# Set-up of the block-diagonal V operand: context loads, V projection, row replication through TensorE, and the order of VectorE's set-up work

A Trainium2 kernel in raw Bass, reviewed for correctness before it was run.

## The reference

~~~python
import numpy as np
import jax
import jax.numpy as jnp
def _softmax(x, axis=-1):
    return jax.nn.softmax(x, axis=axis)
def _gelu(x):
    return jax.nn.gelu(x, approximate=True)
def _silu(x):
    return jax.nn.silu(x)
def _sigmoid(x):
    return jax.nn.sigmoid(x)
def _layernorm(x, axis=-1, eps=1e-05):
    m = jnp.mean(x, axis=axis, keepdims=True)
    v = jnp.var(x, axis=axis, keepdims=True)
    return (x - m) / jnp.sqrt(v + eps)
def _scatter_add(tgt, idx, src, axis=0):
    return tgt.at[idx].add(src)
def _segment_sum(src, seg, n):
    return jax.ops.segment_sum(src, seg, n)
kernel_name = 'mk_xattn_ffn_d1_seqx_r4_91c804'
def setup_inputs(seed: int=0):
    np.random.seed(seed)
    _w = jnp.asarray
    def _rec_inputs():
        import jax
        import jax.numpy as jnp
        _rk = jax.random.key(seed)
        x = -0.0002928 + 1 * jax.random.normal(jax.random.fold_in(_rk, 1), (4, 1024, 256), jnp.float32)
        _lenS = 1024 - jax.random.randint(jax.random.fold_in(_rk, 7), (4,), 0, max(1, 1024 // 4) + 1, jnp.int32)
        _lenS2 = 77 - jax.random.randint(jax.random.fold_in(_rk, 8), (4,), 0, max(1, 77 // 4) + 1, jnp.int32)
        _ctx_1024P = jax.random.normal(jax.random.fold_in(_rk, 11), (4, 16, 256), jnp.float32)
        _ctx_1024c = jax.random.dirichlet(jax.random.fold_in(_rk, 511), 0.3 * jnp.ones((16,), jnp.float32), (4, 77))
        _ctx_1024t = jnp.einsum('bsk,bkd->bsd', _ctx_1024c, _ctx_1024P)
        _ctx_1024t = _ctx_1024t * jax.lax.rsqrt(jnp.mean(jnp.square(_ctx_1024t)) + 1e-12) * 0.953939
        ctx_1024 = -1.39393e-06 + 0.999914 * (_ctx_1024t + 0.3 * jax.random.normal(jax.random.fold_in(_rk, 611), (4, 77, 256), jnp.float32))
        _validS = jnp.arange(1024)[None, :] < _lenS[:, None]
        _validS2 = jnp.arange(77)[None, :] < _lenS2[:, None]
        _causal = jnp.tril(jnp.ones((1024, 1024), dtype=bool))
        mask_SxS2_ik0 = jnp.where(jnp.broadcast_to(_validS2[0:1, :], (1024, 77)), 0, 1).astype(jnp.int32)
        return (x, ctx_1024, mask_SxS2_ik0)
    x, ctx_1024, mask_SxS2_ik0 = _rec_inputs()
    def _L0_xattn_setup():
        import jax, jax.numpy as jnp
        import numpy as np
        D_MODEL = 256
        N_HEAD = 16
        B, S = (2, 512)
        key = jax.random.key(seed)
        ks = jax.random.split(key, 12)
        std = 1.0 / np.sqrt(D_MODEL)
        inp = {'q': jax.random.normal(ks[0], (B, S, D_MODEL), jnp.float32), 'k': jax.random.normal(ks[1], (B, S, D_MODEL), jnp.float32), 'v': jax.random.normal(ks[2], (B, S, D_MODEL), jnp.float32), 'mask': jnp.tril(jnp.ones((S, S), jnp.int32)), 'Wq': jax.random.normal(ks[3], (D_MODEL, D_MODEL), jnp.float32) * std, 'bq': jax.random.normal(ks[4], (D_MODEL,), jnp.float32) * std, 'Wk': jax.random.normal(ks[5], (D_MODEL, D_MODEL), jnp.float32) * std, 'bk': jax.random.normal(ks[6], (D_MODEL,), jnp.float32) * std, 'Wv': jax.random.normal(ks[7], (D_MODEL, D_MODEL), jnp.float32) * std, 'bv': jax.random.normal(ks[8], (D_MODEL,), jnp.float32) * std, 'Wo': jax.random.normal(ks[9], (D_MODEL, D_MODEL), jnp.float32) * std, 'bo': jax.random.normal(ks[10], (D_MODEL,), jnp.float32) * std}
        return inp
    _L0_xattn_all = _L0_xattn_setup()
    _L0_xattn_in = {k: v for k, v in _L0_xattn_all.items() if k in ('Wq', 'bq', 'Wk', 'bk', 'Wv', 'bv', 'Wo', 'bo')}
    del _L0_xattn_all
    def _L0_ffn_setup():
        import jax, jax.numpy as jnp
        import numpy as np
        H = 256
        I = 128
        E = 32
        TOP_K = 6
        N_GROUP = 8
        TOPK_GROUP = 4
        SCALE = 2.5
        N_SHARED = 2
        SI = I * N_SHARED
        B, S = (2, 256)
        key = jax.random.key(seed)
        ks = jax.random.split(key, 8)
        x = jax.random.normal(ks[0], (B, S, H), jnp.float32)
        gate_weight = jax.random.normal(ks[1], (E, H), jnp.float32) * 0.02
        e_score_correction_bias = jax.random.normal(ks[2], (E,), jnp.float32) * 0.01
        experts_gate_up = jax.random.normal(ks[3], (E, 2 * I, H), jnp.float32) * 0.02
        experts_down = jax.random.normal(ks[4], (E, H, I), jnp.float32) * 0.02
        shared_gate_w = jax.random.normal(ks[5], (SI, H), jnp.float32) * 0.02
        shared_up_w = jax.random.normal(ks[6], (SI, H), jnp.float32) * 0.02
        shared_down_w = jax.random.normal(ks[7], (H, SI), jnp.float32) * 0.02
        return {'x': x, 'gate_weight': gate_weight, 'e_score_correction_bias': e_score_correction_bias, 'experts_gate_up': experts_gate_up, 'experts_down': experts_down, 'shared_gate_w': shared_gate_w, 'shared_up_w': shared_up_w, 'shared_down_w': shared_down_w}
    _L0_ffn_all = _L0_ffn_setup()
    _L0_ffn_in = {k: v for k, v in _L0_ffn_all.items() if k in ('gate_weight', 'e_score_correction_bias', 'experts_gate_up', 'experts_down', 'shared_gate_w', 'shared_up_w', 'shared_down_w')}
    del _L0_ffn_all
    return {'x': x, 'ctx_1024': ctx_1024, 'mask_SxS2_ik0': mask_SxS2_ik0, 'L0_xattn_Wq': _L0_xattn_in['Wq'], 'L0_xattn_bq': _L0_xattn_in['bq'], 'L0_xattn_Wk': _L0_xattn_in['Wk'], 'L0_xattn_bk': _L0_xattn_in['bk'], 'L0_xattn_Wv': _L0_xattn_in['Wv'], 'L0_xattn_bv': _L0_xattn_in['bv'], 'L0_xattn_Wo': _L0_xattn_in['Wo'], 'L0_xattn_bo': _L0_xattn_in['bo'], 'L0_ffn_gate_weight': _L0_ffn_in['gate_weight'], 'L0_ffn_e_score_correction_bias': _L0_ffn_in['e_score_correction_bias'], 'L0_ffn_experts_gate_up': _L0_ffn_in['experts_gate_up'], 'L0_ffn_experts_down': _L0_ffn_in['experts_down'], 'L0_ffn_shared_gate_w': _L0_ffn_in['shared_gate_w'], 'L0_ffn_shared_up_w': _L0_ffn_in['shared_up_w'], 'L0_ffn_shared_down_w': _L0_ffn_in['shared_down_w']}
def reference(x, ctx_1024, mask_SxS2_ik0, L0_xattn_Wq, L0_xattn_bq, L0_xattn_Wk, L0_xattn_bk, L0_xattn_Wv, L0_xattn_bv, L0_xattn_Wo, L0_xattn_bo, L0_ffn_gate_weight, L0_ffn_e_score_correction_bias, L0_ffn_experts_gate_up, L0_ffn_experts_down, L0_ffn_shared_gate_w, L0_ffn_shared_up_w, L0_ffn_shared_down_w):
    import jax
    import jax.numpy as jnp
    def _L0_xattn_ref(q, k, v, mask, Wq, bq, Wk, bk, Wv, bv, Wo, bo):
        import jax, jax.numpy as jnp
        import numpy as np
        D_MODEL = 256
        N_HEAD = 16
        B, S = (2, 512)
        H = N_HEAD
        b, s, d = q.shape
        dh = d // H
        def split_heads(x, W, bias):
            y = x @ W.T + bias
            return y.reshape(b, -1, H, dh).transpose(2, 0, 1, 3)
        qh = split_heads(q, Wq, bq)
        kh = split_heads(k, Wk, bk)
        vh = split_heads(v, Wv, bv)
        scale = 1.0 / jnp.sqrt(jnp.float32(dh))
        scores = jnp.einsum('hbsd,hbtd->hbst', qh, kh) * scale
        scores = jnp.where(mask == 0, jnp.float32(-1000000000.0), scores)
        attn = jax.nn.softmax(scores, axis=-1)
        out = jnp.einsum('hbst,hbtd->hbsd', attn, vh)
        out = out.transpose(1, 2, 0, 3).reshape(b, s, d)
        return out @ Wo.T + bo
    def _L0_ffn_ref(x, gate_weight, e_score_correction_bias, experts_gate_up, experts_down, shared_gate_w, shared_up_w, shared_down_w):
        import jax, jax.numpy as jnp
        import numpy as np
        H = 256
        I = 128
        E = 32
        TOP_K = 6
        N_GROUP = 8
        TOPK_GROUP = 4
        SCALE = 2.5
        N_SHARED = 2
        SI = I * N_SHARED
        B, S = (2, 256)
        b, s, h = x.shape
        xf = x.reshape(-1, h)
        T = xf.shape[0]
        logits = xf.astype(jnp.float32) @ gate_weight.astype(jnp.float32).T
        scores = jax.nn.sigmoid(logits)
        sfc = scores + e_score_correction_bias[None, :]
        gs = E // N_GROUP
        group_scores = sfc.reshape(T, N_GROUP, gs).max(axis=-1)
        _, gidx = jax.lax.top_k(group_scores, TOPK_GROUP)
        gmask = jnp.zeros((T, N_GROUP), bool).at[jnp.arange(T)[:, None], gidx].set(True)
        smask = jnp.repeat(gmask, gs, axis=1)
        masked = jnp.where(smask, sfc, 0.0)
        _, topk_idx = jax.lax.top_k(masked, TOP_K)
        tw = jnp.take_along_axis(scores, topk_idx, axis=1)
        tw = tw / (tw.sum(-1, keepdims=True) + 1e-20)
        tw = (tw * SCALE).astype(xf.dtype)
        combine = jnp.zeros((T, E), xf.dtype).at[jnp.arange(T)[:, None], topk_idx].add(tw)
        def expert_step(acc, inp):
            gu, dn, c = inp
            g = xf @ gu[:I].T
            u = xf @ gu[I:].T
            o = jax.nn.silu(g) * u @ dn.T
            return (acc + c[:, None] * o, None)
        routed, _ = jax.lax.scan(expert_step, jnp.zeros_like(xf), (experts_gate_up, experts_down, combine.T))
        sh = jax.nn.silu(xf @ shared_gate_w.T) * (xf @ shared_up_w.T)
        shared_out = sh @ shared_down_w.T
        return (routed + shared_out).reshape(b, s, h)
    x = x + _L0_xattn_ref(_layernorm(x, axis=-1), ctx_1024, ctx_1024, mask_SxS2_ik0, L0_xattn_Wq, L0_xattn_bq, L0_xattn_Wk, L0_xattn_bk, L0_xattn_Wv, L0_xattn_bv, L0_xattn_Wo, L0_xattn_bo)
    x = x + _L0_ffn_ref(_layernorm(x, axis=-1), L0_ffn_gate_weight, L0_ffn_e_score_correction_bias, L0_ffn_experts_gate_up, L0_ffn_experts_down, L0_ffn_shared_gate_w, L0_ffn_shared_up_w, L0_ffn_shared_down_w)
    return x
_drawn_inputs = setup_inputs
def setup_inputs(seed=0):
    import zlib
    import numpy as np
    out = dict(_drawn_inputs(seed))
    spreads = {}
    factors = {'L0_xattn_bq': 3.331,
     'L0_xattn_bk': 8.0,
     'L0_ffn_gate_weight': 6.391,
     'L0_ffn_e_score_correction_bias': 8.0,
     'L0_ffn_experts_gate_up': 5.826,
     'L0_ffn_experts_down': 5.798,
     'L0_ffn_shared_gate_w': 4.235,
     'L0_ffn_shared_up_w': 4.153,
     'L0_ffn_shared_down_w': 4.165}
    for name, (base, spread) in spreads.items():
        noise = np.random.default_rng([zlib.crc32(name.encode()), seed]).standard_normal(out[name].shape)
        drawn = base * np.exp(spread * noise) if base else spread * noise
        out[name] = jnp.asarray(drawn.astype(out[name].dtype))
    for name, factor in factors.items():
        out[name] = (out[name] * factor).astype(out[name].dtype)
    return out
~~~

## The kernel before

This version passed the check below.

Parts that the change does not touch are left out, as marked.

~~~python
import concourse.bass as bass
from concourse import mybir
from contextlib import ExitStack
import numpy as np
B, S, D = 4, 1024, 256
C, H, DH = 77, 16, 16
E, I, TOPK = 32, 128, 6
NG, GS, TOPG = 8, 4, 4
SI = 256
P = 128
KT = D // P
NT = B * S // P
SB = S // P
ROUTE_SCALE = 2.5
EPS = 1e-5
HC = H * C
NCH = -(-HC // P)
PV = DH + 1
HCOLS = 4 * C
MASKED = -float(2 ** 60)
ROW = D + E + 1
REGION = B * S + P
PAD_ROW = E * REGION
NTB = -(-((B * S * TOPK + E * (P - 1)) // P) // 16) * 16
R_ACC = 4
RX = 16
W_LOADS = 5 + 4 * KT + 3 + 3
NPR = NTB // 2
ATT = 7 * 2 * D + 3 * NCH * P + 4 * ROW
UA, UB = 4, RX // 2
def chunk_head(c):
    return min(P * c // C, H - 3)
CONST = {}
def _const_layout():
    at = 0
    for name, n in (("ident", P), ("submask", 2), ("vmask", NCH * 3), ("iota", E), ("region", E),
                    ("jtile", 2), ("third", 3), ("half_neg", E), ("tri", P), ("ones", P), ("rep", HCOLS)):
        CONST[name] = (at, at + n)
        at += n
    return at
NCONST = _const_layout()
def constants():
# ... lines 43 to 68 left out
def build(nc, x, mask, wq, wk, wv, wo, bqk, bvo, ctx_t, gate_w, gate_b, egu, edn, sgu, sdn, const_in, ids_in, out):
    fp32, bf16, i32, u32 = mybir.dt.float32, mybir.dt.bfloat16, mybir.dt.int32, mybir.dt.uint32
    ALU, ACT, AX = mybir.AluOpType, mybir.ActivationFunctionType, mybir.AxisListType
    rows = nc.dram_tensor("rows", (PAD_ROW + P, ROW), fp32, kind="Internal").ap()
    acc = [nc.dram_tensor(f"acc{r}", (REGION, D), fp32, kind="Internal").ap() for r in range(R_ACC)]
    with ExitStack() as ctx:
        def sb(name, shape, dt=fp32):
            return ctx.enter_context(nc.sbuf_tensor(name, shape, dt))
        S_ = {}
        def sem(name):
            S_[name] = ctx.enter_context(nc.semaphore(name))
# ... lines 80 to 136 left out
        sched2 = sb("sched2", [P, 4])
        table = sb("table", [1, 4 * P], i32)
        tails = sb("tails", [1, E], i32)
        att = []
        def carve(base, at, shape):
            n = int(np.prod(shape[1:]))
            v = base[:, at:at + n]
            names = "abcd"[:len(shape) - 1]
            if len(shape) > 2:
                v = v.rearrange("p (%s) -> p %s" % (" ".join(names), " ".join(names)),
                                **{k: d for k, d in zip(names[1:], shape[2:])})
            return v, at + n
        wk_sb, at = carve(wdn, 0, [P, KT, D])
        wv_sb, at = carve(wdn, at, [P, KT, D])
        ctxT, at = carve(wdn, at, [P, KT, B * C])
        ctx3, at = carve(wdn, at, [P, KT, B, 3 * C])
        bv_row, at = carve(wdn, at, [P, D])
        gb_row, at = carve(wdn, at, [P, E])
        bo_f, at = carve(wdn, at, [P, D])
        bo_r, at = carve(wdn, at, [P, D])
        bo_s, at = carve(wdn, at, [P, D])
        assert at <= E * D
        maskw = wgu[:, 0:S].bitcast(i32)
        bo_p = wgu[:, S:S + 3 * P]
        at = 0
        for shape in ([P, 2, D],) * 7 + ([P, 2, NCH * P], [P, NCH, P], [P, 4, ROW]):
            v_, at = carve(work, at, shape)
            att.append(v_)
        assert at == ATT
        xn, xnT, qT, o, oT, x1, xn2T, probs, pT, rowb = att
        pTf = pT.rearrange("p a b -> p (a b)")
        xe, at = carve(work, 0, [P, RX, ROW])
        xeT, at = carve(work, at, [P, 2, 2 * D])
        act, at = carve(work, at, [P, 2, 2 * I])
# ... lines 171 to 174 left out
        acc_in, at = carve(wgu, 0, [P, 2 * R_ACC, B * D])
        shg, at = carve(wgu, at, [P, 2, B * P])
        shh, at = carve(wgu, at, [P, 4, B * P])
        outb, at = carve(wgu, at, [P, 2, B * D])
        assert at <= E * KT * 2 * I
        bank = [ctx.enter_context(nc.psum_tensor(f"bank{i}", [P, 512], fp32)) for i in range(4, 8)]
        sc_ps = ctx.enter_context(nc.psum_tensor("sc_ps", [P, 4, 512], fp32))
        xT_ps = bank[0][:, 0:D].rearrange("p (k n) -> p k n", k=KT)
        pT_ps = [bank[1], bank[2], bank[1]]
        oT_ps = bank[3][:, 0:D]
        x2T_ps = xT_ps
        q_ps = bank[2][:, 0:D]
        pv_ps = bank[3][:, 0:H * PV]
        y_ps = bank[0][:, 0:D]
        lg_ps = bank[1][:, 0:E]
        rk_ps = bank[2][:, 0:E]
        ps8 = [sc_ps[:, i, :] for i in range(4)] + [b[:, :] for b in bank]
        for name in ("ld_const ld_w ld_gate ld_egu ld_edn ld_mask cst_b k_ps kbd_ready v_ps vbd_ready gb_ps gb_ready "
                     "bo_parts mask_ready repb_ready pad_ready pool_go probs_zero setup_read wg_free stats1_ready "
                     "mean1_ready norm1_ready tmp_ready var1_ready "
                     "rstd1_ready sel_zero acc_init pad_init "
                     "xn xT_ps xnT q_ps qT scores score_max0 score_max1 score_sub probs pT_ps0 pT_ps1 pT_ps2 pT0 pT1 pT2 pv o_rcp o "
                     "oT_ps oT y_ps x1 stats2 mv2 var2 rstd2 row_id xn2 x2T_ps xn2T logits gate_exp "
                     "gate_add score sfc gmax gtop gidx ghot gsel masked etop eidx ehot sel wsel wsum_e wsum_r row_w "
                     "rank place placek dest selcum "
                     "counts cnt sch_a sch_b sch_c sch_d sch_e sch_ps table tail_rows "
                     "xeT_ps xeT gu_ps act hid hidT_ps hidT ye_ps ye "
                     "sg_ps shg shh sy_ps acc_sum outb out_st").split():
            sem(name)
        ld_x = [sem(f"ld_x{i}") for i in range(SB)]
        x1_st = [sem(f"x1_st{i}") for i in range(2)]
        xn2T_st = [sem(f"xn2T_st{i}") for i in range(2)]
        scat = [sem(f"scat{i}") for i in range(4)]
# ... lines 208 to 230 left out
        def read_out(eng, name, t, ahead):
            n = t + ahead + 1
            if not isinstance(n, int):
                eng.wait_ge(S_[name], n)
            elif n > 0:
                eng.wait_ge(S_[name], min(n, NT))
        def const(name):
            lo, hi = CONST[name]
            return cst[:, lo:hi]
        block = ctx.enter_context(nc.Block())
        TAILS = [0, 14, 28, E]
        def store_tails(eng, q):
            need(eng, "tail_rows", 0)
            with eng.Fori(TAILS[q], TAILS[q + 1]) as e:
                r = eng.value_load(tails[0:1, bass.ds(e, 1)], min_val=0, max_val=PAD_ROW - P)
                eng.dma_start(rows[bass.ds(r, P), :], padrow[:, :]).then_inc(tails_st[q], 16)
        LEAD, LAG = 1, 5
        FIRST, TRIPS = 7, (NT - LEAD - 7) // UA
        LAST = FIRST + UA * TRIPS
        def over_tiles(eng, step):
            def fixed(n):
                def tile(lag):
                    t = n - lag
                    return (t, t % UA, t // B) if 0 <= t < NT else None
                return tile
            for n in range(-LEAD, FIRST):
                step(fixed(n))
            with eng.Fori(0, TRIPS) as k:
                for u in range(UA):
                    def tile(lag, u=u):
                        base = FIRST + u - lag
                        return (k * UA + base, base % UA, k + base // B)
# ... lines 263 to 269 left out
        BFIRST, BTRIPS = UB - 1, (NPR - UB) // UB
        BLAST = BFIRST + UB * BTRIPS
# ... lines 272 to 282 left out
            with eng.Fori(0, BTRIPS) as k:
                for u in range(UB):
                    def tile(lag, u=u):
                        base = BFIRST + u - lag
                        return (k * UB + base, base % UB, k + base // UB)
                    step(tile)
            in_registers.clear()
            for n in range(BLAST, NPR + 2):
                step(fixed(n))
        @block.sync
        def _(sp):
            sp.dma_start(cst[:, :], const_in[:, :]).then_inc(S_["ld_const"], 16)
            for k in range(KT):
                sp.dma_start(ctxT[:, k, :].rearrange("p (b c) -> p b c", b=B),
                             ctx_t[:, k * P:(k + 1) * P, :].rearrange("b p c -> p b c")).then_inc(S_["ld_w"], 16)
                for i in range(3):
                    sp.dma_start(ctx3[:, k, :, i * C:(i + 1) * C],
                                 ctx_t[:, k * P:(k + 1) * P, :].rearrange("b p c -> p b c")).then_inc(S_["ld_w"], 16)
            sp.dma_start(maskw[0:C, :], mask).then_inc(S_["ld_mask"], 16)
            for s in range(SB):
                sp.dma_start(store[:, s * B * D:(s + 1) * B * D].rearrange("p (b d) -> p b d", b=B),
                             x[:, s * P:(s + 1) * P, :].rearrange("b p d -> p b d")).then_inc(ld_x[s], 16)
            need(sp, "wg_free", 0)
            for e0 in range(0, E, 8):
                sp.dma_start(wgu[:, e0 * 512:(e0 + 8) * 512].rearrange("p (e k n) -> p e k n", e=8, k=KT),
                             egu[e0:e0 + 8].rearrange("e (k p) n -> p e k n", p=P)).then_inc(S_["ld_egu"], 16)
            need(sp, "pad_ready", 0)
            for r in range(R_ACC):
                n0 = B * S if r == 0 else 0
                n = (REGION - n0) // P
                sp.dma_start(acc[r][n0:REGION, :].rearrange("(n p) d -> p n d", p=P),
                             padrow[:, 0:D].unsqueeze(1).broadcast_to([P, n, D])).then_inc(S_["acc_init"], 16)
            sp.dma_start(rows[PAD_ROW:PAD_ROW + P, :], padrow[:, :]).then_inc(tails_st[0], 16)
            sp.dma_start(wsgu[:, :, :], sgu.rearrange("(k p) n -> p k n", p=P)).then_inc(S_["ld_egu"], 16)
            sp.dma_start(wsdn[:, :, :], sdn.rearrange("(k p) n -> p k n", p=P)).then_inc(S_["ld_egu"], 16)
            sp.wait_ge(S_["kbd_ready"], 2)
            need(sp, "vbd_ready", 0, B)
            need(sp, "gb_ready", 0)
            sp.wait_ge(S_["bo_parts"], 9)
            for e0 in range(0, E, 8):
                sp.dma_start(wdn[:, e0 * D:(e0 + 8) * D].rearrange("p (e n) -> p e n", e=8),
                             edn[e0:e0 + 8].rearrange("e p n -> p e n")).then_inc(S_["ld_edn"], 16)
            def st_x1(t, m, s):
                need(sp, "x1", t)
                sp.dma_start(acc[0][bass.ds(s * P + (m * S), P), :], x1[:, m % 2, :]).then_inc(x1_st[m % 2], 16)
            def st_xn2T(t, m, s):
                need(sp, "xn2T", t)
                sp.dma_start(store[:, bass.ds(t * D, D)], xn2T[:, m % 2, :]).then_inc(xn2T_st[m % 2], 16)
            def step(tile):
                at_tile(tile, 3, st_x1)
                at_tile(tile, 3, st_xn2T)
            over_tiles(sp, step)
# ... lines 335 to 370 left out
        def _(pool):
            pool.memset(padrow[:, :], 0.0).then_inc(S_["pad_init"], 1)
            pool.memset(probs[:, :, HC:NCH * P], 0.0).then_inc(S_["probs_zero"], 1)
            pool.memset(selcum[:, :], 0.0).then_inc(S_["selcum"], 1)
            pool.wait_ge(S_["ld_const"], 32)
            pool.wait_ge(S_["pad_init"], 1)
            pool.tensor_copy(padrow[:, ROW - 1:ROW].bitcast(i32), ids[:, NT:NT + 1]).then_inc(S_["pad_ready"], 1)
            need(pool, "var1_ready", 0)
            pool.tensor_tensor(rstd1[:, :], tmp1[:, 0, :], const("half_neg"), ALU.pow).then_inc(S_["rstd1_ready"], 1)
            def scatter(t, m, s):
                need(pool, "dest", t)
# ... lines 382 to 402 left out
            def add_rows(m):
                pool.indirect_dma_start(acc[m % R_ACC][:, :],
                                        bass.IndirectOffsetOnAxis(ap=xe[:, m, ROW - 1:ROW].bitcast(u32), axis=0),
                                        ye[:, m % R_ACC, :], None, compute_op=ALU.add).then_inc(acc_add[m % R_ACC], 16)
            for j in range(RX):
                need(pool, "ye", j)
# ... lines 409 to 419 left out
        def _(a):
            a.dma_start(ids[:, :], ids_in[:, :]).then_inc(S_["ld_const"], 16)
            for dst, src in ((wk_sb, wk), (wv_sb, wv), (wq_sb, wq), (wo_sb, wo), (wg_sb, gate_w)):
                a.dma_start(dst[:, :, :], src.rearrange("(k p) n -> p k n", p=P)).then_inc(S_["ld_w"], 16)
            for i in range(3):
                a.dma_start(bo_f[i:i + 1, :], bvo[1:2, :]).then_inc(S_["ld_w"], 16)
            a.dma_start(bias_qk[:, :], bqk).then_inc(S_["ld_w"], 16)
            a.dma_start(bv_row[0:1, :], bvo[0:1, :]).then_inc(S_["ld_w"], 16)
            a.dma_start(gb_row[0:1, :], gate_b.rearrange("(a n) -> a n", a=1)).then_inc(S_["ld_w"], 16)
            need(a, "norm1_ready", 0)
            def norm1(t, m, s):
# ... lines 431 to 444 left out
            def exps(t, m, s):
                need(a, "score_sub", t)
                a.activation(probs[:, m % 2, 0:HC], probs[:, m % 2, 0:HC], ACT.Exp,
                             scale=float(DH) ** -0.5).then_inc(S_["probs"], 1)
            def ev_pT(f):
                def stage(t, m, s):
# ... lines 451 to 482 left out
            def ev_xeT(i, m, q):
                need(a, "xeT_ps", i)
                freed(a, "gu_ps", i, 2)
                a.activation(xeT[:, m % 2, :], ps8[m % 2], ACT.Copy).then_inc(S_["xeT"], 1)
            def silu(i, m, q):
                need(a, "gu_ps", i)
                freed(a, "hid", i, 2)
                a.activation(act[:, m % 2, :].rearrange("p (w n) -> p w n", w=2),
                             ps8[2 + m % 2].rearrange("p (w n) -> p w n", w=2)[:, :, 0:I], ACT.Silu).then_inc(S_["act"], 1)
            def pstep(tile):
                at_tile(tile, -1, ev_xeT)
                at_tile(tile, 0, silu)
            over_pairs(a, pstep)
            for s in range(SB):
                for h in range(2):
# ... lines 498 to 500 left out
                    elif h == 0:
                        need(a, "gu_ps", NPR - 1)
                    a.activation(shg[:, h, :], ps8[2 * h], ACT.Silu).then_inc(S_["shg"], 1)
        @block.tensor
        def _(pe):
            mm = nc.tensor.matmul
            ident = const("ident")
            pe.wait_ge(S_["ld_const"], 32)
            pe.wait_ge(S_["ld_w"], 16 * W_LOADS)
            for h in range(2):
                for k in range(KT):
                    last = mm(ps8[4 + h][:, 0:B * C], wk_sb[:, k, h * P:(h + 1) * P], ctxT[:, k, :],
                              start=k == 0, stop=k == KT - 1)
            last.then_inc(S_["k_ps"], 1)
            ones_row = const("ones")[0:1, :]
            for b in range(B):
                for c in range(NCH):
                    off, n0 = c * P % C, chunk_head(c) * DH
                    cols = ps8[b][:, c * 48:c * 48 + 48]
                    for k in range(KT):
                        mm(cols, ctx3[:, k, b, off:off + P], wv_sb[:, k, n0:n0 + 48], start=k == 0, stop=False)
                    last = mm(cols, ones_row, bv_row[0:1, n0:n0 + 48], start=False, stop=True)
                last.then_inc(S_["v_ps"], 1)
            mm(bank[2][:, 0:E], ones_row, gb_row[0:1, :], start=True, stop=True).then_inc(S_["gb_ps"], 1)
            need(pe, "mask_ready", 0)
            need(pe, "repb_ready", 0, 3)
            need(pe, "gb_ready", 0)
            pe.wait_ge(S_["kbd_ready"], 2)
            pe.wait_ge(S_["vbd_ready"], B)
            pe.wait_ge(S_["bo_parts"], 9)
            need(pe, "probs_zero", 0)
            def tr_x(t, m, s):
                need(pe, "xn", t)
                read_out(pe, "x1", t, -4)
                if isinstance(t, int):
                    read_out(pe, "xnT", t, -1)
                for k in range(KT):
                    last = nc.tensor.transpose(xT_ps[:, k, :], xn[:, m % 2, k * P:(k + 1) * P], ident)
                last.then_inc(S_["xT_ps"], 1)
            def q_proj(t, m, s):
                need(pe, "xnT", t)
                read_out(pe, "pT1", t, -2)
                if isinstance(t, int):
                    read_out(pe, "qT", t, -1)
# ... lines 545 to 594 left out
            def o_proj(t, m, s):
# ... lines 596 to 599 left out
                for k in range(KT):
                    mm(y_ps, oT[:, m % 2, k * P:(k + 1) * P], wo_sb[:, k, :], start=k == 0, stop=False)
                mm(y_ps, onesb[0:3, :], bo3[:, :], start=False, stop=True).then_inc(S_["y_ps"], 1)
            def tr_x2(t, m, s):
                need(pe, "xn2", t)
# ... lines 605 to 616 left out
            def rank(t, m, s):
# ... lines 618 to 623 left out
                mm(rk_ps, trib[:, :], sel[:, :], start=True, stop=False)
                mm(rk_ps, onesb[:, :], selcum[:, :], start=False, stop=True).then_inc(S_["rank"], 1)
            def step(tile):
                at_tile(tile, 0, qk)
# ... lines 628 to 639 left out
            need(pe, "selcum", NT)
            mm(rk_ps, onesb[:, :], selcum[:, :], start=True, stop=True).then_inc(S_["counts"], 1)
            need(pe, "sch_e", 0)
            for i in range(4):
                last = mm(bank[3][0:1, i * P:(i + 1) * P], sched2[:, i:i + 1], ident, start=True, stop=True)
            last.then_inc(S_["sch_ps"], 1)
            need(pe, "table", 0)
            pe.wait_ge(S_["ld_egu"], 16 * 6)
            pe.wait_ge(S_["ld_edn"], 16 * 4)
            def load_experts(i):
                return [pe.value_load(table[0:1, bass.ds(i * 2 + w, 1)], min_val=0, max_val=E - 1) for w in range(2)]
# ... lines 651 to 700 left out
            def s_down(s):
                need(pe, "shh", s, 2)
                for b in range(B):
                    if s >= 1:
                        pe.wait_ge(S_["outb"], B * (s - 1) + b + 1)
                    for k in range(KT):
                        last = mm(ps8[4 + b][:, 0:D], shh[:, (s % 2) * 2 + k, b * P:(b + 1) * P], wsdn[:, k, :],
                                  start=k == 0, stop=k == KT - 1)
                    last.then_inc(S_["sy_ps"], 1)
            for s in range(SB + 1):
                if s < SB:
                    s_up(s)
                if s >= 1:
                    s_down(s - 1)
        @block.vector
        def _(v):
            tt, ts, red = v.tensor_tensor, v.tensor_scalar, v.tensor_reduce
            for s in range(SB):
                v.wait_ge(ld_x[s], 16)
                for b in range(B):
                    t = s * B + b
                    last = v.bn_stats(stats1[:, t, :], store[:, t * D:(t + 1) * D])
            last.then_inc(S_["stats1_ready"], 1)
            v.wait_ge(S_["stats1_ready"], 1)
            me, mo = stats1[:, :, 1], stats1[:, :, 4]
            ve, vo = stats1[:, :, 2], stats1[:, :, 5]
            tt(mean1[:, :], me, mo, ALU.add).then_inc(S_["mean1_ready"], 1)
            tt(tmp1[:, 0, :], me, mo, ALU.subtract).then_inc(S_["tmp_ready"], 1)
            tt(tmp1[:, 1, :], ve, vo, ALU.add).then_inc(S_["tmp_ready"], 1)
            v.wait_ge(S_["tmp_ready"], 2)
            tt(tmp1[:, 0, :], tmp1[:, 0, :], tmp1[:, 0, :], ALU.mult).then_inc(S_["tmp_ready"], 1)
            ts(tmp1[:, 1, :], tmp1[:, 1, :], 1.0 / D, EPS, ALU.mult, ALU.add).then_inc(S_["tmp_ready"], 1)
            v.wait_ge(S_["mean1_ready"], 1)
            ts(mean1[:, :], mean1[:, :], 0.5, None, ALU.mult).then_inc(S_["mean1_ready"], 1)
            v.wait_ge(S_["tmp_ready"], 4)
            v.scalar_tensor_tensor(tmp1[:, 0, :], tmp1[:, 0, :], 0.25, tmp1[:, 1, :], ALU.mult,
                                   ALU.add).then_inc(S_["var1_ready"], 1)
            v.wait_ge(S_["ld_const"], 32)
            v.tensor_copy(repb[:, :], const("rep")[0:C, :]).then_inc(S_["repb_ready"], 1)
            v.tensor_copy(trib[:, :], const("tri")).then_inc(S_["repb_ready"], 1)
            v.tensor_copy(onesb[:, :], const("ones")).then_inc(S_["repb_ready"], 1)
            v.wait_ge(S_["ld_mask"], 16)
            ts(maskb[:, :], maskw[0:C, :], 0.0, MASKED, ALU.is_equal, ALU.mult).then_inc(S_["mask_ready"], 1)
            v.wait_ge(S_["mask_ready"], 1)
            v.wait_ge(S_["ld_w"], 16 * W_LOADS)
            hi, mid, lo = (bo_p[0:3, i * P:(i + 1) * P].bitcast(bf16) for i in range(3))
            f, r, acc3 = bo_f[0:3, :], bo_r[0:3, :], bo_s[0:3, :]
            third = const("third")
            steps = (lambda: v.tensor_copy(hi, f),
                     lambda: tt(r, f, hi, ALU.subtract),
                     lambda: v.tensor_copy(mid, r),
                     lambda: tt(r, r, mid, ALU.subtract),
                     lambda: v.tensor_copy(lo, r),
                     lambda: ts(acc3, hi, third[0:3, 0:1], None, ALU.mult),
                     lambda: v.scalar_tensor_tensor(acc3, mid, third[0:3, 1:2], acc3, ALU.mult, ALU.add),
                     lambda: v.scalar_tensor_tensor(acc3, lo, third[0:3, 2:3], acc3, ALU.mult, ALU.add),
                     lambda: v.tensor_copy(bo3[:, :], acc3))
            for i, one in enumerate(steps):
                one().then_inc(S_["bo_parts"], 1)
                v.wait_ge(S_["bo_parts"], i + 1)
            v.nop().then_inc(S_["wg_free"], 1)
            need(v, "k_ps", 0)
            for h in range(2):
                for sub in range(2):
                    last = ts(kbd[:, h, :, sub * C:(sub + 1) * C],
                              ps8[4 + h][:, 0:B * C].rearrange("p (b c) -> p b c", b=B),
                              bias_qk[:, 2 + h:3 + h], const("submask")[:, sub:sub + 1], ALU.add, ALU.mult)
                last.then_inc(S_["kbd_ready"], 1)
            for b in range(B):
                need(v, "v_ps", b)
                vm = const("vmask").rearrange("p (c j) -> p c j", c=NCH)
                tt(vbd[:, b, :, :, 0:DH].rearrange("p c j d -> p (c j) d"),
                   ps8[b][:, 0:NCH * 48].rearrange("p (c d) -> p c d", d=DH),
                   const("vmask").unsqueeze(2).broadcast_to([P, NCH * 3, DH]), ALU.mult)
                v.tensor_copy(vbd[:, b, :, :, DH], vm).then_inc(S_["vbd_ready"], 1)
            need(v, "gb_ps", 0)
            v.tensor_copy(gbias[:, :], bank[2][:, 0:E]).then_inc(S_["gb_ready"], 1)
            need(v, "rstd1_ready", 0)
            v.wait_ge(S_["mean1_ready"], 2)
            v.scalar_tensor_tensor(shift1[:, :], mean1[:, :], -1.0, rstd1[:, :], ALU.mult,
                                   ALU.mult).then_inc(S_["norm1_ready"], 1)
            need(v, "gb_ready", 0)
            need(v, "probs_zero", 0)
            mx4 = mx[:, :].rearrange("p (r h) -> p r h", r=4)
            def four(half):
                return sc_ps[:, 2 * half:2 * half + 2, 0:HCOLS].rearrange("p r (h c) -> p r h c", h=4)
            def row_max(half):
                def stage(t, m, s):
                    if half == 0:
                        need(v, "scores", t)
# ... lines 791 to 804 left out
            def inverse_sums(t, m, s):
                need(v, "pv", t)
                v.reciprocal(rsum[:, :], pvv[:, :, DH]).then_inc(S_["o_rcp"], 1)
            def normalise(t, m, s):
                need(v, "o_rcp", t)
                freed(v, "oT_ps", t, 2)
                tt(o[:, m % 2, :].rearrange("p (h n) -> p h n", h=H), pvv[:, :, 0:DH],
                   rsum[:, :].unsqueeze(2).broadcast_to([P, H, DH]), ALU.mult).then_inc(S_["o"], 1)
            def residual(t, m, s):
                need(v, "y_ps", t)
                stored(v, x1_st, m, s)
                tt(x1[:, m % 2, :], y_ps, store[:, bass.ds(t * D, D)], ALU.add).then_inc(S_["x1"], 1)
            def x1_stats(t, m, s):
                need(v, "x1", t)
# ... lines 819 to 822 left out
            def x1_var_eps(t, m, s):
                need(v, "mv2", t)
                freed(v, "rstd2", t, 2)
                ts(var2[:, m % 2:m % 2 + 1], mv2[:, m % 2, 1:2], EPS, None, ALU.add).then_inc(S_["var2"], 1)
            def norm2(t, m, s):
                need(v, "rstd2", t)
                stored(v, scat, m, s)
                ts(rowb[:, m, 0:D], x1[:, m % 2, :], mv2[:, m % 2, 0:1], rstd2[:, m % 2:m % 2 + 1],
                   ALU.subtract, ALU.mult).then_inc(S_["xn2"], 1)
            iota = const("iota")
            def gate_add(t, m, s):
                need(v, "gate_exp", t)
                ts(gsum[:, :], gexp[:, m % 2, :], 1.0, None, ALU.add).then_inc(S_["gate_add"], 1)
            def sigmoid(t, m, s):
                need(v, "gate_add", t)
                v.reciprocal(score[:, :], gsum[:, :]).then_inc(S_["score"], 1)
            def corrected(t, m, s):
                need(v, "score", t)
                tt(sfc[:, :], score[:, :], gbias[:, :], ALU.add).then_inc(S_["sfc"], 1)
            def group_max(t, m, s):
                need(v, "sfc", t)
# ... lines 844 to 850 left out
            def group_onehot(t, m, s):
                need(v, "gidx", t)
                tt(ghot[:, :, :], iota[:, 0:NG].unsqueeze(2).broadcast_to([P, NG, TOPG]),
                   gidx[:, 0:TOPG].unsqueeze(1).broadcast_to([P, NG, TOPG]), ALU.is_equal).then_inc(S_["ghot"], 1)
            def group_select(t, m, s):
                need(v, "ghot", t)
                red(gsel[:, :], ghot[:, :, :], AX.X, ALU.add).then_inc(S_["gsel"], 1)
            def mask_groups(t, m, s):
                need(v, "gsel", t)
                tt(masked[:, :].rearrange("p (g n) -> p g n", g=NG), sfc[:, :].rearrange("p (g n) -> p g n", g=NG),
                   gsel[:, :].unsqueeze(2).broadcast_to([P, NG, GS]), ALU.mult).then_inc(S_["masked"], 1)
            def expert_top(t, m, s):
                need_apart(v, "masked", t)
# ... lines 864 to 867 left out
            def expert_onehot(t, m, s):
                need(v, "eidx", t)
                tt(ehot[:, :, :], iota.unsqueeze(2).broadcast_to([P, E, TOPK]),
                   eidx[:, 0:TOPK].unsqueeze(1).broadcast_to([P, E, TOPK]), ALU.is_equal).then_inc(S_["ehot"], 1)
            def expert_select(t, m, s):
                need(v, "ehot", t)
# ... lines 874 to 878 left out
            def sum_guard(t, m, s):
                need(v, "wsel", t)
                ts(wsum[:, 1:2], wsum[:, 0:1], 1e-20, None, ALU.add).then_inc(S_["wsum_e"], 1)
            def sum_inverse(t, m, s):
                need(v, "wsum_e", t)
                v.reciprocal(wsum[:, 2:3], wsum[:, 1:2]).then_inc(S_["wsum_r"], 1)
            def row_weights(t, m, s):
                need(v, "wsum_r", t)
                ts(rowb[:, m, D:D + E], wsel[:, :], wsum[:, 2:3], ROUTE_SCALE, ALU.mult,
                   ALU.mult).then_inc(S_["row_w"], 1)
            def place_all(t, m, s):
                need(v, "rank", t)
                tt(place[:, :], rk_ps, const("region"), ALU.add).then_inc(S_["place"], 1)
            def count_on(t, m, s):
                tt(selcum[:, :], selcum[:, :], sel[:, :], ALU.add).then_inc(S_["selcum"], 1)
            def place_chosen(t, m, s):
                need(v, "place", t)
                tt(placek[:, :, :], ehot[:, :, :].rearrange("p e k -> p k e"),
                   place[:, :].unsqueeze(1).broadcast_to([P, TOPK, E]), ALU.mult).then_inc(S_["placek"], 1)
            def place_index(t, m, s):
                need(v, "placek", t)
                dest_free(v, m, s)
                with nc.allow_low_precision(reason="whole numbers below 2**24"):
                    red(dest[:, m % 2, 0:TOPK], placek[:, :, :], AX.X, ALU.add).then_inc(S_["dest"], 1)
            def step(tile):
                at_tile(tile, 3, residual)
# ... lines 905 to 938 left out
            need(v, "cnt", 0)
            tt(tails[0:1, :], cnt[0:1, :], const("region")[0:1, :], ALU.add).then_inc(S_["tail_rows"], 1)
            cmp = pTf[:, 0:E * E].rearrange("p (a b) -> p a b", a=E)
            ts(blkcum[:, :], const("iota"), float(P), None, ALU.mult).then_inc(S_["sch_a"], 1)
            v.wait_ge(S_["sch_a"], 1)
            tt(cmp, cnt[:, :].unsqueeze(2).broadcast_to([P, E, E]),
               blkcum[:, :].unsqueeze(1).broadcast_to([P, E, E]), ALU.is_gt).then_inc(S_["sch_a"], 1)
            v.wait_ge(S_["sch_a"], 2)
            red(blocks[:, :], cmp, AX.X, ALU.add).then_inc(S_["sch_a"], 1)
            v.wait_ge(S_["sch_a"], 3)
            tt(cmp, const("iota").unsqueeze(2).broadcast_to([P, E, E]),
               const("iota").unsqueeze(1).broadcast_to([P, E, E]), ALU.is_ge).then_inc(S_["sch_a"], 1)
            v.wait_ge(S_["sch_a"], 4)
            tt(cmp, cmp, blocks[:, :].unsqueeze(1).broadcast_to([P, E, E]), ALU.mult).then_inc(S_["sch_a"], 1)
            v.wait_ge(S_["sch_a"], 5)
            red(blkcum[:, :], cmp, AX.X, ALU.add).then_inc(S_["sch_b"], 1)
            v.wait_ge(S_["sch_b"], 1)
            le = cmp[:, 0:2, :]
# ... lines 957 to 959 left out
            v.wait_ge(S_["sch_c"], 1)
            red(sched[:, 0:2], le, AX.X, ALU.add).then_inc(S_["sch_c"], 1)
            tt(cmp[:, 2:4, :], le, blocks[:, :].unsqueeze(1).broadcast_to([P, 2, E]), ALU.mult).then_inc(S_["sch_c"], 1)
            v.wait_ge(S_["sch_c"], 3)
            red(sched[:, 2:4], cmp[:, 2:4, :], AX.X, ALU.add).then_inc(S_["sch_d"], 1)
            v.wait_ge(S_["sch_d"], 1)
            tt(sched[:, 2:4], jt, sched[:, 2:4], ALU.subtract).then_inc(S_["sch_d"], 1)
            v.wait_ge(S_["sch_d"], 2)
            ts(sched[:, 2:4], sched[:, 2:4], float(P), None, ALU.mult).then_inc(S_["sch_d"], 1)
            v.wait_ge(S_["sch_d"], 3)
            v.scalar_tensor_tensor(sched[:, 2:4], sched[:, 0:2], float(REGION), sched[:, 2:4], ALU.mult,
                                   ALU.add).then_inc(S_["sch_d"], 1)
            v.wait_ge(S_["sch_d"], 4)
            ts(sched2[:, 2:4], sched[:, 2:4], float(PAD_ROW), None, ALU.min)
            ts(sched2[:, 0:2], sched[:, 0:2], float(E - 1), None, ALU.min).then_inc(S_["sch_e"], 1)
            need(v, "sch_ps", 0)
            v.tensor_copy(table[:, :], bank[3][0:1, :]).then_inc(S_["table"], 1)
            need(v, "table", 0)
            def hidden(i, m, q):
                need(v, "act", i)
                freed(v, "hidT_ps", i, 2)
                tt(hid[:, m % 2, :].rearrange("p (w n) -> p w n", w=2), act[:, m % 2, :].rearrange("p (w n) -> p w n", w=2),
                   ps8[2 + m % 2].rearrange("p (w n) -> p w n", w=2)[:, :, I:2 * I], ALU.mult).then_inc(S_["hid"], 1)
            def ev_hidT(i, m, q):
                need(v, "hidT_ps", i)
                freed(v, "ye_ps", i, 2)
                v.tensor_copy(hidT[:, m % 2, :], ps8[4 + m % 2][:, 0:2 * I]).then_inc(S_["hidT"], 1)
            def weigh(i, m, q):
                for w in range(2):
# ... lines 989 to 994 left out
                    ts(ye[:, r, :], ps8[6 + m % 2][:, w * D:(w + 1) * D], xe[:, 2 * m + w, bass.ds(e + D, 1)], None,
                       ALU.mult).then_inc(S_["ye"], 1)
            def pstep(tile):
                at_tile(tile, 0, hidden)
# ... lines 999 to 1001 left out
            def s_hidden(s):
                for h in range(2):
                    v.wait_ge(S_["shg"], 2 * s + h + 1)
                    if s >= 2:
                        need(v, "sy_ps", s - 2, B)
                    tt(shh[:, (s % 2) * 2 + h, :], shg[:, h, :], ps8[2 * h + 1], ALU.mult).then_inc(S_["shh"], 1)
            def s_sum(s):
                v.wait_ge(ld_acc[s % 2], 16 * R_ACC * (s // 2 + 1))
                a0 = acc_in[:, (s % 2) * R_ACC, :]
                for r in range(1, R_ACC):
                    tt(a0, a0, acc_in[:, (s % 2) * R_ACC + r, :], ALU.add).then_inc(S_["acc_sum"], 1)
                    v.wait_ge(S_["acc_sum"], s * (R_ACC - 1) + r)
                if s >= 2:
                    v.wait_ge(S_["out_st"], 16 * (s - 1))
                for b in range(B):
                    v.wait_ge(S_["sy_ps"], s * B + b + 1)
                    tt(outb[:, s % 2, b * D:(b + 1) * D], ps8[4 + b][:, 0:D], a0[:, b * D:(b + 1) * D],
                       ALU.add).then_inc(S_["outb"], 1)
            for s in range(SB + 1):
                if s < SB:
# ... lines 1022 to 1024 left out
def kernel(x, ctx_1024, mask_SxS2_ik0, L0_xattn_Wq, L0_xattn_bq, L0_xattn_Wk, L0_xattn_bk, L0_xattn_Wv, L0_xattn_bv,
# ... lines 1026 to 1047 left out
    aps = [nc.dram_tensor(n, a.shape, mybir.dt.from_np(a.dtype), kind="ExternalInput").ap() for n, a in arrays.items()]
    out = nc.dram_tensor("out", (B, S, D), mybir.dt.float32, kind="ExternalOutput").ap()
# ... lines 1050 to 1052 left out
~~~

## The change

The set-up no longer loads three extra copies of the transposed context. V is projected once per batch as 77 context rows by 256 columns and copied to SBUF. Each of the ten 128-row chunks is then replicated for all four batches by one matmul against the constant `rep`. VectorE's set-up is reordered so that the constant casts, the mask, `kbd` and the V row copies come early and TensorE waits less.

~~~diff
--- before.py
+++ after.py
@@ -23,9 +23,9 @@
 PAD_ROW = E * REGION
 NTB = -(-((B * S * TOPK + E * (P - 1)) // P) // 16) * 16
 R_ACC = 4
 RX = 16
-W_LOADS = 5 + 4 * KT + 3 + 3
+W_LOADS = 5 + KT + 3 + 3
 NPR = NTB // 2
 ATT = 7 * 2 * D + 3 * NCH * P + 4 * ROW
 UA, UB = 4, RX // 2
 def chunk_head(c):
@@ -148,9 +148,9 @@
             return v, at + n
         wk_sb, at = carve(wdn, 0, [P, KT, D])
         wv_sb, at = carve(wdn, at, [P, KT, D])
         ctxT, at = carve(wdn, at, [P, KT, B * C])
-        ctx3, at = carve(wdn, at, [P, KT, B, 3 * C])
+        v_rows, at = carve(wdn, at, [P, B, D])
         bv_row, at = carve(wdn, at, [P, D])
         gb_row, at = carve(wdn, at, [P, E])
         bo_f, at = carve(wdn, at, [P, D])
         bo_r, at = carve(wdn, at, [P, D])
@@ -188,9 +188,9 @@
         y_ps = bank[0][:, 0:D]
         lg_ps = bank[1][:, 0:E]
         rk_ps = bank[2][:, 0:E]
         ps8 = [sc_ps[:, i, :] for i in range(4)] + [b[:, :] for b in bank]
-        for name in ("ld_const ld_w ld_gate ld_egu ld_edn ld_mask cst_b k_ps kbd_ready v_ps vbd_ready gb_ps gb_ready "
+        for name in ("ld_const ld_w ld_gate ld_egu ld_edn ld_mask cst_b k_ps kbd_ready v_ps v_rows vx_ps vbd_ready gb_ps gb_ready "
                      "bo_parts mask_ready repb_ready pad_ready pool_go probs_zero setup_read wg_free stats1_ready "
                      "mean1_ready norm1_ready tmp_ready var1_ready "
                      "rstd1_ready sel_zero acc_init pad_init "
                      "xn xT_ps xnT q_ps qT scores score_max0 score_max1 score_sub probs pT_ps0 pT_ps1 pT_ps2 pT0 pT1 pT2 pv o_rcp o "
@@ -243,8 +243,9 @@
             need(eng, "tail_rows", 0)
             with eng.Fori(TAILS[q], TAILS[q + 1]) as e:
                 r = eng.value_load(tails[0:1, bass.ds(e, 1)], min_val=0, max_val=PAD_ROW - P)
                 eng.dma_start(rows[bass.ds(r, P), :], padrow[:, :]).then_inc(tails_st[q], 16)
+        V_BANK = [0, 1, 2, 3, 7]
         LEAD, LAG = 1, 5
         FIRST, TRIPS = 7, (NT - LEAD - 7) // UA
         LAST = FIRST + UA * TRIPS
         def over_tiles(eng, step):
@@ -294,11 +295,8 @@
             sp.dma_start(cst[:, :], const_in[:, :]).then_inc(S_["ld_const"], 16)
             for k in range(KT):
                 sp.dma_start(ctxT[:, k, :].rearrange("p (b c) -> p b c", b=B),
                              ctx_t[:, k * P:(k + 1) * P, :].rearrange("b p c -> p b c")).then_inc(S_["ld_w"], 16)
-                for i in range(3):
-                    sp.dma_start(ctx3[:, k, :, i * C:(i + 1) * C],
-                                 ctx_t[:, k * P:(k + 1) * P, :].rearrange("b p c -> p b c")).then_inc(S_["ld_w"], 16)
             sp.dma_start(maskw[0:C, :], mask).then_inc(S_["ld_mask"], 16)
             for s in range(SB):
                 sp.dma_start(store[:, s * B * D:(s + 1) * B * D].rearrange("p (b d) -> p b d", b=B),
                              x[:, s * P:(s + 1) * P, :].rearrange("b p d -> p b d")).then_inc(ld_x[s], 16)
@@ -315,9 +313,9 @@
             sp.dma_start(rows[PAD_ROW:PAD_ROW + P, :], padrow[:, :]).then_inc(tails_st[0], 16)
             sp.dma_start(wsgu[:, :, :], sgu.rearrange("(k p) n -> p k n", p=P)).then_inc(S_["ld_egu"], 16)
             sp.dma_start(wsdn[:, :, :], sdn.rearrange("(k p) n -> p k n", p=P)).then_inc(S_["ld_egu"], 16)
             sp.wait_ge(S_["kbd_ready"], 2)
-            need(sp, "vbd_ready", 0, B)
+            need(sp, "vbd_ready", 0, NCH)
             need(sp, "gb_ready", 0)
             sp.wait_ge(S_["bo_parts"], 9)
             for e0 in range(0, E, 8):
                 sp.dma_start(wdn[:, e0 * D:(e0 + 8) * D].rearrange("p (e n) -> p e n", e=8),
@@ -513,21 +511,24 @@
                               start=k == 0, stop=k == KT - 1)
             last.then_inc(S_["k_ps"], 1)
             ones_row = const("ones")[0:1, :]
             for b in range(B):
-                for c in range(NCH):
-                    off, n0 = c * P % C, chunk_head(c) * DH
-                    cols = ps8[b][:, c * 48:c * 48 + 48]
-                    for k in range(KT):
-                        mm(cols, ctx3[:, k, b, off:off + P], wv_sb[:, k, n0:n0 + 48], start=k == 0, stop=False)
-                    last = mm(cols, ones_row, bv_row[0:1, n0:n0 + 48], start=False, stop=True)
-                last.then_inc(S_["v_ps"], 1)
+                for k in range(KT):
+                    mm(ps8[b][0:C, 0:D], ctxT[:, k, b * C:(b + 1) * C], wv_sb[:, k, :], start=k == 0, stop=False)
+                mm(ps8[b][0:C, 0:D], ones_row[:, 0:C], bv_row[0:1, :], start=False, stop=True).then_inc(S_["v_ps"], 1)
             mm(bank[2][:, 0:E], ones_row, gb_row[0:1, :], start=True, stop=True).then_inc(S_["gb_ps"], 1)
+            need(pe, "v_rows", 0, B)
+            for c in range(NCH):
+                off, n0 = c * P % C, chunk_head(c) * DH
+                last = mm(ps8[V_BANK[c // 2]][:, (c % 2) * 48 * B:(c % 2 + 1) * 48 * B].rearrange("p (b n) -> p b n", b=B),
+                          const("rep")[0:C, off:off + P], v_rows[0:C, :, n0:n0 + 48], start=True, stop=True)
+                if c % 2 == 1:
+                    last.then_inc(S_["vx_ps"], 1)
             need(pe, "mask_ready", 0)
             need(pe, "repb_ready", 0, 3)
             need(pe, "gb_ready", 0)
             pe.wait_ge(S_["kbd_ready"], 2)
-            pe.wait_ge(S_["vbd_ready"], B)
+            pe.wait_ge(S_["vbd_ready"], NCH)
             pe.wait_ge(S_["bo_parts"], 9)
             need(pe, "probs_zero", 0)
             def tr_x(t, m, s):
                 need(pe, "xn", t)
@@ -714,8 +715,14 @@
                     s_down(s - 1)
         @block.vector
         def _(v):
             tt, ts, red = v.tensor_tensor, v.tensor_scalar, v.tensor_reduce
+            v.wait_ge(S_["ld_const"], 32)
+            v.tensor_copy(repb[:, :], const("rep")[0:C, :]).then_inc(S_["repb_ready"], 1)
+            v.tensor_copy(trib[:, :], const("tri")).then_inc(S_["repb_ready"], 1)
+            v.tensor_copy(onesb[:, :], const("ones")).then_inc(S_["repb_ready"], 1)
+            v.wait_ge(S_["ld_mask"], 16)
+            ts(maskb[:, :], maskw[0:C, :], 0.0, MASKED, ALU.is_equal, ALU.mult).then_inc(S_["mask_ready"], 1)
             for s in range(SB):
                 v.wait_ge(ld_x[s], 16)
                 for b in range(B):
                     t = s * B + b
@@ -734,14 +741,21 @@
             ts(mean1[:, :], mean1[:, :], 0.5, None, ALU.mult).then_inc(S_["mean1_ready"], 1)
             v.wait_ge(S_["tmp_ready"], 4)
             v.scalar_tensor_tensor(tmp1[:, 0, :], tmp1[:, 0, :], 0.25, tmp1[:, 1, :], ALU.mult,
                                    ALU.add).then_inc(S_["var1_ready"], 1)
-            v.wait_ge(S_["ld_const"], 32)
-            v.tensor_copy(repb[:, :], const("rep")[0:C, :]).then_inc(S_["repb_ready"], 1)
-            v.tensor_copy(trib[:, :], const("tri")).then_inc(S_["repb_ready"], 1)
-            v.tensor_copy(onesb[:, :], const("ones")).then_inc(S_["repb_ready"], 1)
-            v.wait_ge(S_["ld_mask"], 16)
-            ts(maskb[:, :], maskw[0:C, :], 0.0, MASKED, ALU.is_equal, ALU.mult).then_inc(S_["mask_ready"], 1)
+            need(v, "k_ps", 0)
+            for h in range(2):
+                for sub in range(2):
+                    last = ts(kbd[:, h, :, sub * C:(sub + 1) * C],
+                              ps8[4 + h][:, 0:B * C].rearrange("p (b c) -> p b c", b=B),
+                              bias_qk[:, 2 + h:3 + h], const("submask")[:, sub:sub + 1], ALU.add, ALU.mult)
+                last.then_inc(S_["kbd_ready"], 1)
+            vm = const("vmask").rearrange("p (c j) -> p c j", c=NCH)
+            for b in range(B):
+                need(v, "v_ps", b)
+                v.tensor_copy(v_rows[0:C, b, :], ps8[b][0:C, 0:D]).then_inc(S_["v_rows"], 1)
+            for b in range(B):
+                v.tensor_copy(vbd[:, b, :, :, DH], vm)
             v.wait_ge(S_["mask_ready"], 1)
             v.wait_ge(S_["ld_w"], 16 * W_LOADS)
             hi, mid, lo = (bo_p[0:3, i * P:(i + 1) * P].bitcast(bf16) for i in range(3))
             f, r, acc3 = bo_f[0:3, :], bo_r[0:3, :], bo_s[0:3, :]
@@ -758,22 +772,13 @@
             for i, one in enumerate(steps):
                 one().then_inc(S_["bo_parts"], 1)
                 v.wait_ge(S_["bo_parts"], i + 1)
             v.nop().then_inc(S_["wg_free"], 1)
-            need(v, "k_ps", 0)
-            for h in range(2):
-                for sub in range(2):
-                    last = ts(kbd[:, h, :, sub * C:(sub + 1) * C],
-                              ps8[4 + h][:, 0:B * C].rearrange("p (b c) -> p b c", b=B),
-                              bias_qk[:, 2 + h:3 + h], const("submask")[:, sub:sub + 1], ALU.add, ALU.mult)
-                last.then_inc(S_["kbd_ready"], 1)
-            for b in range(B):
-                need(v, "v_ps", b)
-                vm = const("vmask").rearrange("p (c j) -> p c j", c=NCH)
-                tt(vbd[:, b, :, :, 0:DH].rearrange("p c j d -> p (c j) d"),
-                   ps8[b][:, 0:NCH * 48].rearrange("p (c d) -> p c d", d=DH),
-                   const("vmask").unsqueeze(2).broadcast_to([P, NCH * 3, DH]), ALU.mult)
-                v.tensor_copy(vbd[:, b, :, :, DH], vm).then_inc(S_["vbd_ready"], 1)
+            for c in range(NCH):
+                need(v, "vx_ps", c // 2)
+                tt(vbd[:, :, c, :, 0:DH],
+                   ps8[V_BANK[c // 2]][:, (c % 2) * 48 * B:(c % 2 + 1) * 48 * B].rearrange("p (b j d) -> p b j d", b=B, j=3),
+                   vm[:, c, :].unsqueeze(1).unsqueeze(3).broadcast_to([P, B, 3, DH]), ALU.mult).then_inc(S_["vbd_ready"], 1)
             need(v, "gb_ps", 0)
             v.tensor_copy(gbias[:, :], bank[2][:, 0:E]).then_inc(S_["gb_ready"], 1)
             need(v, "rstd1_ready", 0)
             v.wait_ge(S_["mean1_ready"], 2)
~~~

## The check

The check is the build for the chip, then a run in the instruction-level simulator with its race detector on. The run must end, and the outputs must be finite and agree with the reference within bounds. The ways it can end:

A. it passes
B. a data race: two accesses to the same memory (SBUF, PSUM or DRAM) that nothing orders, a PSUM bank conflict among them
C. a semaphore race: a wait that different increments can meet, or an increment or clear that is not ordered with a wait and can change what the wait sees
D. deadlock or hang: instructions wait on each other for ever, whether the build finds the cycle, the simulator stops, or the run times out
E. NaN or inf turns up in an output or on the way
F. wrong values: finite, but they differ from the reference by more than the check allows
G. a read of memory that was never written or still holds another tile's data, or an access out of bounds
H. the build refuses the kernel: no space, an operand or instruction that the hardware rules do not allow, or a check of the builder such as low-precision accumulation
I. the chip stops the program with an error

## The review, before the run

**Load count.** On `ld_w`, sync now issues KT = 2 loads of `ctxT`. The scalar queue issues 5 weights, 3 copies of `bo_f`, and one each of `bias_qk`, `bv_row` and `gb_row`. That is 13, and `5 + KT + 3 + 3` is 13, so the wait is neither short nor unreachable.

**`kbd` moved ahead of VectorE's own `ld_w` wait.** It reads `bias_qk`, a DMA target. `need(v, "k_ps", 0)` covers this, because TensorE waited for `16 * W_LOADS` before the matmul that raises `k_ps`. `submask` is covered by the `ld_const` wait, now at the top.

**PSUM banks.**
- K uses `ps8[4]` and `ps8[5]`, V rows use 0 to 3, and the gate bias uses 6.
- The replication reuses 0 to 3 and adds 7. `need(pe, "v_rows", 0, B)` waits for four copies, so all V reads of banks 0 to 3 are finished. Bank 7 has no visible earlier user.
- Each bank holds two chunks of 48·4 = 192 columns, 384 of 512. `vx_ps` rises only after the odd chunk, and VectorE waits for `c // 2 + 1`, so it never reads a bank that TensorE is still writing.
- The second `start=True` in a bank clears bits, not data, as the Trainium skill's PSUM page states. The first chunk's group is already complete. The old code opened ten groups in one bank the same way.
- The tile loop reuses all banks only after `kbd_ready` 2, `vbd_ready` 10 and `gb_ready`.

**Semaphores.** `v_ps` has 4 increments, `v_rows` 4, `vx_ps` 5 and `vbd_ready` 10. The waits on `vbd_ready` in both sync and TensorE became `NCH`. Each has one incrementing engine.

**Ones column of `vbd`.** `v.tensor_copy(vbd[:, b, :, :, DH], vm)` has no increment. It precedes the ten counted writes on the same in-order engine, so the tenth covers it. The earlier code relied on this for its uncounted `tt`. The bytes are disjoint from `0:DH`.

**Reuse of `wdn`.** `v_rows` is 1024 columns where `ctx3` had 1848, so the carve fits. Sync overwrites it with `edn` only after `vbd_ready` 10, which follows `vx_ps` 5 and hence every read of `v_rows`. `wk_sb`, `gb_row` and the `bo` rows are covered by `kbd_ready`, `gb_ready` and `bo_parts`.

**Reuse of `wgu`.** `maskb` moved earlier. `v.wait_ge(S_["mask_ready"], 1)` and the `bo_parts` waits still precede the `wg_free` nop.

**Deadlock.** TensorE waits for `v_rows`. VectorE needs `ld_x`, `k_ps` and `v_ps` to get there, all issued before TensorE's wait. VectorE's `vx_ps` wait comes after `v_rows`. No cycle is visible.

**Indices.** Chunk row p must hold context row (128c + p) mod 77. `off` is at most 76, so `off + P` is at most 204, inside the 308 columns of `rep`. The mask path's use of `rep` implies a tiled identity, though the lines that build it are not shown. For c = 9, `chunk_head` is 13, so `n0 + 48` is 256. Columns past 1232 have finite V values and zero probabilities.

**Initialisation.** The contraction covers partitions 0 to 76. `v_rows[0:C]` is fully written over four batches and 256 columns, so no NaN enters the sum.

**Shapes.** The V output is [77, 256] from [128, 77] and [128, 256]. The replication is [128, 4, 48] from [77, 128] and [77, 4, 48]. The masking `tt` has three free dimensions (4, 3, 16) on output, PSUM input and broadcast. The Trainium skill's page on DVE scalar operands gives this instruction three 3-D patterns, so it just fits. Only one input is in PSUM.

**Numerics.** The projection keeps its summation order, and the extra pass multiplies by one and adds zeros in fp32. Routing should see the same V.

Least trusted: the three-free-dimension `tt` and the 3-D moving operand, forms with no visible precedent. Next is the unseen content of `rep`.

A 90%, B 3%, C 1%, D 1%, E 0.5%, F 1.5%, G 0.5%, H 2%, I 0.5%

Forecast: A.

## The result

The version passed the check.

## An earlier try

An earlier version of this change failed with a data race:

~~~text
PsumBankConflict: PSUM bank conflict (core 0): DVE READ(sc_ps) and the earlier PE WRITE(sc_ps) both use PSUM bank 4, partitions 0-31, and nothing orders them: the earlier instruction is PE instruction #19 and engine DVE is only synchronized with PE instructions through #18. Two engines may not access one 2048-byte PSUM bank within the same 32-partition quadrant at the same time, reads included and whether or not their bytes overlap (here partitions 0-127 on PE and 0-127 on DVE): the bank is one single-ported RAM per partition and the hardware does not arbitrate. On trn2 the NEFF runs to completion and NRT reports TRAINIUM_NC_ERROR_TYPE_PSUM_COLLISION (NRT_EXEC_COMPLETED_WITH_ERR, code 1004), a colliding read can return corrupted data and a colliding Activation or DVE write is mostly dropped; measured for every pairing of a PE write, an Activation read or write and a DVE read or write in one block, clean across quadrants and across banks. Order the two with a semaphore wait, or put them on different banks. (neuron-cc's scheduler fences such pairs, in a pass concourse does not run; Tile serializes the accesses to each PSUM bank.)
[cut]
~~~

From that version to this one:

~~~diff
--- before.py
+++ after.py
@@ -513,21 +513,22 @@
             ones_row = const("ones")[0:1, :]
             for b in range(B):
                 for k in range(KT):
                     mm(ps8[b][0:C, 0:D], ctxT[:, k, b * C:(b + 1) * C], wv_sb[:, k, :], start=k == 0, stop=False)
                 mm(ps8[b][0:C, 0:D], ones_row[:, 0:C], bv_row[0:1, :], start=False, stop=True).then_inc(S_["v_ps"], 1)
             mm(bank[2][:, 0:E], ones_row, gb_row[0:1, :], start=True, stop=True).then_inc(S_["gb_ps"], 1)
             need(pe, "v_rows", 0, B)
             for c in range(NCH):
                 off, n0 = c * P % C, chunk_head(c) * DH
-                mm(ps8[V_BANK[c // 2]][:, (c % 2) * 48 * B:(c % 2 + 1) * 48 * B].rearrange("p (b n) -> p b n", b=B),
-                   const("rep")[0:C, off:off + P], v_rows[0:C, :, n0:n0 + 48], start=True, stop=True
-                   ).then_inc(S_["vx_ps"], 1)
+                last = mm(ps8[V_BANK[c // 2]][:, (c % 2) * 48 * B:(c % 2 + 1) * 48 * B].rearrange("p (b n) -> p b n", b=B),
+                          const("rep")[0:C, off:off + P], v_rows[0:C, :, n0:n0 + 48], start=True, stop=True)
+                if c % 2 == 1:
+                    last.then_inc(S_["vx_ps"], 1)
             need(pe, "mask_ready", 0)
             need(pe, "repb_ready", 0, 3)
             need(pe, "gb_ready", 0)
             pe.wait_ge(S_["kbd_ready"], 2)
             pe.wait_ge(S_["vbd_ready"], NCH)
             pe.wait_ge(S_["bo_parts"], 9)
             need(pe, "probs_zero", 0)
             def tr_x(t, m, s):
                 need(pe, "xn", t)
@@ -767,19 +768,19 @@
                      lambda: ts(acc3, hi, third[0:3, 0:1], None, ALU.mult),
                      lambda: v.scalar_tensor_tensor(acc3, mid, third[0:3, 1:2], acc3, ALU.mult, ALU.add),
                      lambda: v.scalar_tensor_tensor(acc3, lo, third[0:3, 2:3], acc3, ALU.mult, ALU.add),
                      lambda: v.tensor_copy(bo3[:, :], acc3))
             for i, one in enumerate(steps):
                 one().then_inc(S_["bo_parts"], 1)
                 v.wait_ge(S_["bo_parts"], i + 1)
             v.nop().then_inc(S_["wg_free"], 1)
             for c in range(NCH):
-                need(v, "vx_ps", c)
+                need(v, "vx_ps", c // 2)
                 tt(vbd[:, :, c, :, 0:DH],
                    ps8[V_BANK[c // 2]][:, (c % 2) * 48 * B:(c % 2 + 1) * 48 * B].rearrange("p (b j d) -> p b j d", b=B, j=3),
                    vm[:, c, :].unsqueeze(1).unsqueeze(3).broadcast_to([P, B, 3, DH]), ALU.mult).then_inc(S_["vbd_ready"], 1)
             need(v, "gb_ps", 0)
             v.tensor_copy(gbias[:, :], bank[2][:, 0:E]).then_inc(S_["gb_ready"], 1)
             need(v, "rstd1_ready", 0)
             v.wait_ge(S_["mean1_ready"], 2)
             v.scalar_tensor_tensor(shift1[:, :], mean1[:, :], -1.0, rstd1[:, :], ALU.mult,
                                    ALU.mult).then_inc(S_["norm1_ready"], 1)
~~~

## Which parts matter

Each of these was run through the same check:

- the change without its part at lines 529 to 718 (from `pe.wait_ge(S_["vbd_ready"], B)`) of the kernel before: deadlocked ("DeadlockException: Deadlock detected! / simulate(): machine quiescent with 19 timeline(s) still parked — deadlock: /   core 0 I-1543: parked on SemWait { wait: SyncWait { sync_type: semaphore, id: 125, ant_name: Some("norm1_ready"), wait_mode: sem_ge_imm, wait_value: Some(1), wait_reg: None }, receive_overhead_ns: 8 }")
- the change without its part at lines 738 to 775 (from `v.wait_ge(S_["ld_const"], 32)`) of the kernel before: read memory that it had not written, or went out of bounds ("RuntimeError: Attempt to read data for psum tensor sc_ps (id: 5) accessed memory that's partially uninitialized")

## Why

The riskiest place is the PSUM bank that holds two chunks, and the earlier try decides it. Chunks `2i` and `2i+1` share `ps8[V_BANK[i]]`, in columns 0 to 191 and 192 to 383. In that try every matmul incremented `vx_ps`, and VectorE waited with `need(v, "vx_ps", c)`. VectorE could then read chunk 0 while TensorE wrote chunk 1 to other columns of the same bank.

The tool reported a bank conflict on `sc_ps`, with VectorE synchronized through TensorE instruction #18 and colliding with #19. The code gives 4 K matmuls, 12 V matmuls and 1 gate-bias matmul, 17 in all. If the tool counts matmuls from one, #18 is chunk 0 and #19 is chunk 1.

This version increments under `if c % 2 == 1:` and waits with `need(v, "vx_ps", c // 2)`. Each wait is met only after both writes to that bank. While VectorE reads one bank, TensorE can be writing only a later one. The diff from the failing try contains nothing else.

Banks 0 to 3 are used twice, first for V rows and then for replicated chunks. `need(pe, "v_rows", 0, B)` holds TensorE until four copies have finished, which orders both the PSUM reuse and the SBUF read of `v_rows`. A smaller count would leave a later batch unordered (not run).

`V_BANK` skips bank 6. `gbias` is copied from `bank[2]` only after the ten masking multiplies, so a chunk there would have destroyed the gate bias first (not run).

Writer and reader of `ps8[b]` had to change together. The run that kept the old VectorE code from `v.wait_ge(S_["ld_const"], 32)` shows it. The old `tt` reads 128 partitions by 480 columns, while the new projection writes only `ps8[b][0:C, 0:D]`, 77 by 256. The tool stopped on a partially uninitialized read of `sc_ps`.

The constant casts and the mask were moved, and the inserted half of the move is needed. Without the inserted block, nothing increments `mask_ready`. In VectorE's code `v.wait_ge(S_["mask_ready"], 1)` stands before the instruction that increments `norm1_ready`. VectorE would stop there, and the scalar queue then waits at `need(a, "norm1_ready", 0)`. The printed message names a wait for `norm1_ready`, without its engine; the rest is read from the code.

The left-out part also held the TensorE wait `pe.wait_ge(S_["vbd_ready"], NCH)`, but this deadlock says nothing about it. Both TensorE and sync also wait for `gb_ready`, which VectorE increments after all ten multiplies. A stale count of `B` in either place may therefore have been covered anyway (not run).

`W_LOADS` is 5 + 2 + 3 + 3 = 13, and 13 loads increment `ld_w`. Keeping `4 * KT` would wait for 19 loads and never end (not run).

No cycle arises among the new semaphores. TensorE issues `k_ps`, all of `v_ps` and `gb_ps` before it waits for `v_rows`. VectorE makes the four `v_rows` copies before its first `vx_ps` wait.

The indices stay in range: `off` is at most 76, so `off + P` is at most 204 of the 308 columns of `rep`, and `n0 + 48` ends at 256 for the last chunk. The content of `rep` is built in lines left out; the passing output supports it. The runs show agreement within the bounds, not bit equality, and they do not show whether the change is faster.

## On a chip

The bank ordering rests on semaphores attached to the producing matmuls, and the tool message says that an unordered pair can collide on trn2; the second `start=True` in a bank clears status bits and not data, by the Trainium skill's PSUM page. How exactly the chip reproduces V through the extra fp32 pass, and whether the new order saves time, rests on nothing shown.

## The review in hindsight

The forecast was right. The step that decided it was "`vx_ps` rises only after the odd chunk, and VectorE waits for `c // 2 + 1`, so it never reads a bank that TensorE is still writing." The earlier try failed at exactly that place, with one increment per chunk, so the review had closed the live risk with the right two lines.

The list of least trusted places was less apt, though the percentages did put a race (3%) above a refused build (2%). It named the "three-free-dimension `tt` and the 3-D moving operand" as least trusted, and both went through the build and the run. The bank pairing was the place where a small difference, in the increment and the matching wait, separates a pass from a conflict, and it deserved to be named as the most fragile.

The review credited the raised `vbd_ready` counts with protecting `wdn` and the tile loop. That is true, but it did not say that `gb_ready`, waited on by the same two engines and incremented later in VectorE's order, covers much of the same ground.

## What to carry to other kernels

When several matmul outputs are packed into one PSUM bank and another engine drains them, signal once per bank, after the last write to it, and let the reader wait by bank; check as well that the writer waits for the drain before it uses the bank again. A semaphore per output, with a reader that waits only for its own output, orders the bytes but not later writes to the bank: the earlier try failed on disjoint columns. When a producer's layout in PSUM changes or a block of set-up is moved, change the reader and remove or insert both halves together; the runs with one half missing ended in an uninitialized read and in a deadlock.
